# A change to a kernel

A Trainium2 kernel in raw Bass. Each change is traced through the code before it is run; then its result is given, and at the end why.

## The inputs

From the reference program:

~~~python
kernel_name = 'mk_seq_postln_d1_jaxref_r4_5ff36b'
~~~

The reference program's inputs, by name, type and shape:

~~~text
L0_attn_x: float32 [8, 512, 256]
L0_attn_W_disp: float32 [256, 256]
L0_attn_W_val: float32 [256, 256]
L0_attn_rel_pos_emb: float32 [64, 16]
L0_attn_strain_fused_w: float32 [32, 16]
L0_attn_strain_fused_b: float32 [32]
L0_attn_pos_proj_w: float32 [16, 16]
L0_attn_bond_out_w: float32 [1, 16]
L0_attn_damage_out_w: float32 [1, 16]
L0_attn_damage_out_b: float32 [1]
L0_attn_c_proj_w: float32 [256, 256]
L0_ffn_W1: float32 [1024, 256]
L0_ffn_b1: float32 [1024]
L0_ffn_W2: float32 [256, 1024]
L0_ffn_b2: float32 [256]
~~~

## The kernel

This version passes the check below. Parts that the changes do not touch are left out, as marked.

~~~python
import concourse.bass as bass
from concourse import mybir
from concourse.alu_op_type import AluOpType as ALU
from contextlib import ExitStack
ACT = mybir.ActivationFunctionType
AX_X = mybir.AxisListType.X
F32 = mybir.dt.float32
P = 128
B, T, C = 8, 512, 256
NH, HS, BD = 16, 16, 16
W = 64
FF = 4 * C
EPS = 1e-5
HPG = P // (2 * BD)
HG = NH // HPG
CC = C // P
TB = T // P
KB = T // W
MS = W // 4
SLOTS = 8
BAND = 2 * W
VW = HS + 1
FC = FF // P
HALF = 2 * P
LEAD = 6
TANH, COMBINE, MASK, MAXIMUM, EXP = 5, 7, 9, 10, 15
VALUES = 9
BANDS, STRIDE = 21, 6
TURN_O = (31, 37, 43, 47)
PROJECT = (32, 38, 44, 48)
TURN0, TURN1 = 45, 59
HIDDEN = (46, 49, 50, 51, 61, 62, 63, 64)
FEED = (53, 54, 66, 68)
NEXT_G = (55, 56, 57, 57)
G_ORDER = (2, 3, 0, 1)
HIDDEN_BANK = (1, 0, 1, 0, 0, 1, 0, 1)
FEED_BANK = (1, 0, 0, 1)
MAGIC = 1.5 * 2.0 ** 23
MASKED = -1e30
POOL_SLOTS = frozenset(w for w in range(W) if w % 4 != 3)
def on_pool(w):
    return sum(1 for v in range(w) if v in POOL_SLOTS)
NP_ = on_pool(W)
def first_token(w):
    return W - 4 - 4 * (w // 4)
def post_ln_block(nc, xT, x_rows, w_disp, w_valT, relT, strain_wT, strain_b, pos_wT, bond_w, damage_w,
                  damage_b, c_projT, w1T, b1, w2T, b2, out):
    scratch = nc.dram_tensor("band_scratch", (KB, W, NH * BAND), F32, kind="Internal").ap()
    with ExitStack() as ctx:
        def sb(name, *shape):
            return ctx.enter_context(nc.sbuf_tensor(name, list(shape), F32))
        def sem(name):
            return ctx.enter_context(nc.semaphore(name))
        ring = sb("ring", P, SLOTS, HG, T)
        G = sb("G", P, HG, W + T)
# ... lines 56 to 58 left out
        L = sb("L", P, TB * HG, 2, W, HPG)
        E_ = sb("E_", P, TB, NH, W)
        band = sb("band", P, 4, HPG, BAND)
        pt_sb = sb("pt_sb", P, 2, HPG, P)
        V1 = sb("V1", P, KB, NH, VW)
        o_sb = sb("o_sb", P, 2, C)
        oT_sb = sb("oT_sb", P, 2, CC, P)
# ... lines 66 to 68 left out
        mx = sb("mx", P, TB * NH)
# ... lines 70 to 95 left out
        def ps(name):
            return ctx.enter_context(nc.psum_tensor(name, [P, 512], F32))
        lg_ps = [ps("lg_ps0"), ps("lg_ps1")]
        lt_ps = ps("lt_ps")
        G_ps = ctx.enter_context(nc.psum_tensor("G_ps", [P, 2, T], F32))
# ... lines 101 to 109 left out
        g_full, g_evac = sem("g_full"), sem("g_evac")
# ... lines 111 to 114 left out
        tanh_done, logit_done, masked = sem("tanh_done"), sem("logit_done"), sem("masked")
        max_done, sub_done, exp_done = sem("max_done"), sem("sub_done"), sem("exp_done")
        skew_out = [sem(f"skew_out{i}") for i in range(TB)]
# ... lines 118 to 122 left out
        cp_full, sum_done, stat_done = sem("cp_full"), sem("sum_done"), sem("stat_done")
        aggr_done, ve_done, rstd_done = sem("aggr_done"), sem("ve_done"), sem("rstd_done")
        norm_done = sem("norm_done")
        xt_full, xt_evac, b2_added = sem("xt_full"), sem("xt_evac"), sem("b2_added")
        h_full, h_gelu = sem("h_full"), sem("h_gelu")
        f2_full = sem("f2_full")
        stored = sem("stored")
        def wait(eng, s, n):
            if not isinstance(n, int) or n > 0:
                eng.wait_ge(s, n)
        def batches(eng, body):
            body(0, main=True, post=False, late=False, ahead=True)
            body(1, main=True, post=True, late=False, ahead=True)
            with eng.Fori(2, B - 1) as j:
                body(j, main=True, post=True, late=True, ahead=True)
            body(B - 1, main=True, post=True, late=True, ahead=False)
            body(B, main=False, post=True, late=True, ahead=False)
            body(B + 1, main=False, post=False, late=True, ahead=False)
        def due(j, step, at, post, late):
            if post and step == at:
                return j - 1
            if late and step == at - W:
                return j - 2
            return None
        block = ctx.enter_context(nc.Block())
        @block.sync
        def _(sp):
            def load(dst, src, s):
                sp.dma_start(dst, src).then_inc(s, 16)
# ... lines 152 to 174 left out
            for a in range(2):
                sp.dma_start(zdst[:, 2 * a:2 * a + 2, :], ez.rearrange("p (a n) -> p a n", a=2)).then_inc(scratch_zero, 16)
            def body(j, main, post, late, ahead):
                if ahead:
                    wait(sp, g_full, 4 * j + 4)
                    load(xg[:], xT[bass.ds(j + 1, 1)].rearrange("a (c p) t -> p (a c) t", p=P), xg_in)
                if not (post or late):
                    sp.wait_ge(scratch_zero, 32)
                if post:
                    wait(sp, v_full, 4 * j - 4)
                    load(xv[:, :, W:W + T], xT[bass.ds(j - 1, 1)].rearrange("a (c p) t -> p (a c) t", p=P), xv_in)
                if late:
                    wait(sp, norm_done, 8 * j - 8)
                    load(out[bass.ds(j - 2, 1)].rearrange("a (n p) c -> p (a n) c", p=P), xt[:], stored)
                if post:
                    wait(sp, stored, 16 * j - 16)
                    load(xt[:], x_rows[bass.ds(j - 1, 1)].rearrange("a (n p) c -> p (a n) c", p=P), xt_in)
                    sp.wait_ge(scratch_zero, 32)
                    wait(sp, pv_done, 16 * j - 16)
                    for tb in range(TB):
                        wait(sp, exp_done, 4 * j - 4 + tb + 1)
                        for half in range(2):
                            src = E_[64 * half:64 * half + 64, tb, :, :]
                            dst = bass.AP(tensor=scratch.tensor, offset=(2 * tb + half) * W * NH * BAND + 1,
                                          ap=[[NH * BAND + 1, W], [BAND, NH], [1, W]])
                            sp.dma_start(dst, src).then_inc(skew_out[tb], 16)
                    for n in range(TB * HG):
                        tb, hg = n // HG, n % HG
                        if hg == 0:
                            sp.wait_ge(scratch_zero, 32)
                            wait(sp, skew_out[tb], 32 * j)
                        wait(sp, pt_full, 16 * j - 16 + max(n - 3, 0))
                        src = scratch[2 * tb:2 * tb + 2, :, hg * HPG * BAND:(hg + 1) * HPG * BAND]
                        load(band[:, n % 4, :, :].rearrange("p h n -> p (h n)"),
                             src.rearrange("k r n -> (k r) n"), band_in[n % 4])
# ... lines 210 to 212 left out
        def _(act):
            act.wait_ge(loads_b, 80)
            nc.scalar.mul(dbias[:, 1:2], dbias[:, 0:1], 0.5).then_inc(prep_done, 1)
            act.wait_ge(loads_c, 32)
            nc.scalar.activation(wtmp, w1[:].rearrange("p a b -> p (a b)"), ACT.Abs,
                                 accum_out=tern[:, 0:1]).then_inc(tern_sum, 1)
            act.wait_ge(tern_sum, 1)
            nc.scalar.activation(wtmp, w2[:].rearrange("p a b -> p (a b)"), ACT.Abs,
                                 accum_out=tern[:, 1:2]).then_inc(tern_sum, 1)
            def gelu(j, w):
                v = ring[:, w % SLOTS, :, first_token(w):T]
                wait(act, diff_pool, NP_ * j + on_pool(w + 1))
                wait(act, diff_dve, W * j + w + 1)
                nc.scalar.activation(v, v, ACT.Gelu, bias=posb[:, w:w + 1]).then_inc(gelu_done, 1)
            def logits_out(j, m):
                wait(act, slot_used, W * j + 4 * m + 4)
                wait(act, lt_full, 16 * j + m - 1)
                nc.scalar.copy(lg_sb[:, m % 2, :], lg_ps[m % 2][:]).then_inc(lg_evac, 1)
            def hidden_gelu(j, n):
                wait(act, h_full, 8 * j + n + 1)
                if n == 4:
                    wait(act, f2_full, 4 * j + 2)
                if n == 0:
                    wait(act, f2_full, 4 * j)
                for i in range(2):
                    f = 2 * (n % 4) + i
                    ins = nc.scalar.activation(hT[:, f, :], ms_ps[HIDDEN_BANK[n]][:, i * HALF:(i + 1) * HALF],
                                               ACT.Gelu, bias=b1_sb[:, f:f + 1])
                ins.then_inc(h_gelu, 1)
            def body(j, main, post, late, ahead):
                for step in range(W):
                    if main:
                        gelu(j, step)
                    if post and step == 0:
                        logits_out(j - 1, MS - 1)
                    if main and step % 4 == 0 and step:
                        logits_out(j, step // 4 - 1)
                    if post and step == TANH:
                        wait(act, lt_evac, 16 * j)
                        nc.scalar.activation(L[:, :, 1, :, :], L[:, :, 1, :, :], ACT.Tanh,
                                             bias=dbias[:, 1:2], scale=0.5).then_inc(tanh_done, 1)
                    if post and step == EXP:
                        wait(act, sub_done, 1 * j)
                        for tb in range(TB):
                            e = E_[:, tb, :, :].rearrange("p b c -> p (b c)")
                            nc.scalar.activation(e, e, ACT.Exp).then_inc(exp_done, 1)
                    for n in range(8):
                        if (b := due(j, step, HIDDEN[n] + 1, post, late)) is not None:
                            hidden_gelu(b, n)
            act.wait_ge(prep_done, 5)
            act.wait_ge(pos_made, 2)
            batches(act, body)
        def strain_operands(w, hg):
            k, lo = W - 1 - w, first_token(w)
            now = G[:, hg:hg + 2, W + lo:W + T] if hg else G_ps[:, :, lo:T]
            return ring[:, w % SLOTS, hg:hg + 2, lo:T], G[:, hg:hg + 2, W + lo - k:W + T - k], now
        @block.gpsimd
        def _(pool):
            nc.gpsimd.memset(ones[:], 1.0).then_inc(tern_step, 1)
            pool.wait_ge(tern_step, 1)
            nc.gpsimd.affine_select(out=ident[:], in_=ones[:], pattern=[[-1, P]], compare_op=ALU.is_equal, fill=0.0,
                                    base=0, channel_multiplier=1).then_inc(prep_done, 1)
            nc.gpsimd.memset(mask[:], 0.0).then_inc(tern_step, 1)
            pool.wait_ge(tern_step, 2)
            nc.gpsimd.affine_select(out=mask[:], in_=mask[:], pattern=[[1, W]], compare_op=ALU.is_ge, fill=MASKED,
                                    base=1 - W, channel_multiplier=1).then_inc(prep_done, 1)
            nc.gpsimd.memset(minus_half[:], -0.5).then_inc(prep_done, 1)
            nc.gpsimd.memset(V1[:, :, :, HS:VW], 1.0).then_inc(prep_done, 1)
            pool.wait_ge(prep_done, 5)
            def strain(j, w):
                if w in POOL_SLOTS:
                    wait(pool, g_evac, 4 * j + 4)
                    wait(pool, slot_used, 64 * j + w - SLOTS + 1)
                    out_w, past, now = strain_operands(w, 2)
                    nc.gpsimd.tensor_tensor(out_w, past, now, ALU.subtract).then_inc(diff_pool, 1)
            def rstd_of(j, n):
                wait(pool, ve_done, 8 * j + n + 1)
                nc.gpsimd.tensor_tensor(rstd[:, n:n + 1], ve[:, n:n + 1], minus_half[:], ALU.pow).then_inc(rstd_done, 1)
            def add_b2(j, half):
                wait(pool, xt_full, 2 * j + half + 1)
                for n in range(2):
                    ins = nc.gpsimd.tensor_tensor(xt[:, 2 * half + n, :], xt[:, 2 * half + n, :], b2_sb[:], ALU.add)
                ins.then_inc(b2_added, 1)
            def body(j, main, post, late, ahead):
                for step in range(W):
                    if main and step < W - LEAD:
                        strain(j, step + LEAD)
                    if ahead and step >= W - LEAD:
                        strain(j + 1, step + LEAD - W)
                    if post and step == MASK:
                        wait(pool, logit_done, 1 * j)
                        nc.gpsimd.tensor_tensor(E_[:, 0, :, :], E_[:, 0, :, :],
                                                mask[:].unsqueeze(1).to_broadcast([P, NH, W]),
                                                ALU.add).then_inc(masked, 1)
                    for tb in range(TB):
                        if post and step == PROJECT[tb] + 1:
                            rstd_of(j - 1, tb)
                    for half, turn in ((0, TURN0), (1, TURN1)):
                        if (b := due(j, step, turn + 1, post, late)) is not None:
                            add_b2(b, half)
                    for n in range(TB):
                        if (b := due(j, step, FEED[n] + 2, post, late)) is not None:
                            rstd_of(b, TB + n)
            pool.wait_ge(pos_made, 2)
            for w in range(LEAD):
                strain(0, w)
            batches(pool, body)
        @block.vector
        def _(dve):
            for z in (ring[0:64, 1, 0, 0:P], ring[0:16, 1, 1, 0:P], wlog[:]):
                ins = nc.vector.memset(z, 0.0)
            ins.then_inc(zeros_done, 1)
            nc.vector.memset(E_[:], 0.0).then_inc(zeros_done, 1)
            for z in (G[:, :, 0:W], xv[:, :, 0:W], lg_ps[0][:], lg_ps[1][:]):
                ins = nc.vector.memset(z, 0.0)
            ins.then_inc(zeros_done, 1)
            dve.wait_ge(wc_made, 1)
            for c in range(CC):
                ins = nc.vector.tensor_copy(Wc[:, c, :, :].rearrange("p g n -> p (g n)"), ms_ps[c][:])
            ins.then_inc(wc_made, 1)
            dve.wait_ge(pos_made, 1)
            nc.vector.tensor_scalar(posb[:], lt_ps[:, 0:W], sbias[:, 0:1], None, ALU.add).then_inc(pos_made, 1)
            def ternary():
                def step(ins):
                    steps[0] += 1
                    ins.then_inc(tern_step, 1)
                    dve.wait_ge(tern_step, steps[0])
                steps = [2]
                dve.wait_ge(tern_tot, 1)
                step(nc.vector.tensor_scalar(tern[:, 2:4], o_ps[:, 0:2], 1.0 / (FF * C), 1e-8, ALU.mult, ALU.max))
                step(nc.vector.reciprocal(tern[:, 4:6], tern[:, 2:4]))
                for n, wt in enumerate((w1, w2)):
                    v = wt[:].rearrange("p a b -> p (a b)")
                    r = wtmp
                    step(nc.vector.tensor_scalar(r, v, tern[:, 4 + n:5 + n], MAGIC, ALU.mult, ALU.add))
                    step(nc.vector.tensor_scalar(r, r, MAGIC, 1.0, ALU.subtract, ALU.min))
                    step(nc.vector.scalar_tensor_tensor(out=r, in0=r, scalar=-1.0, in1=v, op0=ALU.max, op1=ALU.subtract))
                    step(nc.vector.tensor_tensor(v, v, r, ALU.add))
                nc.vector.tensor_copy(tern[:, 6:7], tern[:, 4:5]).then_inc(tern_done, 1)
            def g_copy(j):
                for n, hg in enumerate(G_ORDER):
                    wait(dve, g_full, 4 * j + n + 1)
                    if n == 0:
                        wait(dve, diff_pool, NP_ * j)
                        wait(dve, diff_dve, W * j)
                    nc.vector.tensor_copy(G[:, hg, W:W + T], g_ps[hg]).then_inc(g_evac, 1)
                wait(dve, g_evac, 4 * j + 4)
            def strain(j, w):
                wait(dve, slot_used, 64 * j + w - SLOTS + 1)
                for hg in (0,) if w in POOL_SLOTS else (0, 2):
                    out_w, past, now = strain_operands(w, hg)
                    ins = nc.vector.tensor_tensor(out_w, past, now, ALU.subtract)
                ins.then_inc(diff_dve, 1)
            def logits_turned(j, m):
                wait(dve, lt_full, 16 * j + m + 1)
                if m == 0:
                    wait(dve, logit_done, 1 * j)
                nc.vector.tensor_copy(L[:, :, :, 4 * m:4 * m + 4, :].rearrange("p g y w h -> p g y (w h)"),
                                      lt_ps[:].rearrange("p (g y r) -> p g y r", g=TB * HG, y=2)).then_inc(lt_evac, 1)
            e_rows = E_[:].rearrange("p a b c -> p (a b) c")
            def combine(j):
                wait(dve, tanh_done, 1 * j)
                for tb in range(TB):
                    wait(dve, skew_out[tb], 32 * j - 32)
                for h in range(HPG):
                    ins = nc.vector.scalar_tensor_tensor(
                        out=E_[:].rearrange("p a (g h) w -> p (a g) h w", h=HPG)[:, :, h, :], in0=L[:, :, 1, :, h],
                        scalar=-5.0, in1=L[:, :, 0, :, h], op0=ALU.mult, op1=ALU.add)
                ins.then_inc(logit_done, 1)
            def maximum(j):
                wait(dve, masked, 1 * j)
                nc.vector.tensor_reduce(mx[:], e_rows, AX_X, ALU.max).then_inc(max_done, 1)
            def less_maximum(j):
                wait(dve, max_done, 1 * j)
                nc.vector.tensor_tensor(e_rows, e_rows, mx[:].unsqueeze(2).to_broadcast([P, TB * NH, W]),
                                        ALU.subtract).then_inc(sub_done, 1)
            def values_out(j, n):
                wait(dve, v_full, 4 * j + n + 1)
                nc.vector.tensor_copy(V1[:, 2 * n:2 * n + 2, :, 0:HS].rearrange("p k h d -> p (k h) d"),
                                      ms_ps[n % 2][:].rearrange("p (k d) -> p k d", d=HS)).then_inc(v_evac, 1)
            def band_turned(j, n):
                wait(dve, pt_full, 16 * j + n + 1)
                wait(dve, pv_done, 16 * j + max(n - 1, 0))
                nc.vector.tensor_copy(pt_sb[:, n % 2, :, :].rearrange("p h t -> p (h t)"),
                                      ms_ps[n % 2][:]).then_inc(pt_evac, 1)
            def attention_out(j, tb):
                o = o_ps[:, 0:NH * VW].rearrange("p (h d) -> p h d", d=VW)
                wait(dve, pv_done, 16 * j + 4 * tb + 4)
                nc.vector.reciprocal(rden[:, tb % 2, :], o[:, :, HS]).then_inc(den_done, 1)
                wait(dve, den_done, 4 * j + tb + 1)
                wait(dve, ot_full, 4 * j + max(tb - 1, 0))
                nc.vector.tensor_tensor(o_sb[:, tb % 2, :].rearrange("p (h d) -> p h d", d=HS), o[:, :, 0:HS],
                                        rden[:, tb % 2, :].unsqueeze(2).to_broadcast([P, NH, HS]),
                                        ALU.mult).then_inc(o_norm, 1)
            def attention_turned(j, tb):
                wait(dve, ot_full, 4 * j + tb + 1)
                wait(dve, cp_full, 4 * j + max(tb - 1, 0))
                nc.vector.tensor_copy(oT_sb[:, tb % 2, :, :].rearrange("p c t -> p (c t)"),
                                      ms_ps[0][:, 0:CC * P]).then_inc(ot_evac, 1)
            def sum_and_stats(j, n, arrived, value):
                row = xt[:, n % TB, :]
                product = ms_ps[1 if n < TB else FEED_BANK[n - TB]][:, 0:C]
                wait(dve, arrived, value)
                nc.vector.tensor_tensor(row, product, row, ALU.add).then_inc(sum_done, 1)
                wait(dve, sum_done, 8 * j + n + 1)
                nc.vector.bn_stats(stats[:, n, :], row).then_inc(stat_done, 1)
                dve.wait_ge(zeros_done, 3)
                wait(dve, stat_done, 8 * j + n + 1)
                nc.vector.bn_aggr(mv[:, n, :], stats[:, n, :]).then_inc(aggr_done, 1)
                wait(dve, aggr_done, 8 * j + n + 1)
                nc.vector.tensor_scalar(ve[:, n:n + 1], mv[:, n, 1:2], EPS, None, ALU.add).then_inc(ve_done, 1)
            def normalise(j, n):
                wait(dve, rstd_done, 8 * j + n + 1)
                nc.vector.tensor_scalar(xt[:, n % TB, :], xt[:, n % TB, :], mv[:, n, 0:1], rstd[:, n:n + 1],
                                        ALU.subtract, ALU.mult).then_inc(norm_done, 1)
            def tokens_turned(j, half):
                wait(dve, xt_full, 2 * j + half + 1)
                if half:
                    wait(dve, h_full, 8 * j + 4)
                else:
                    wait(dve, h_full, 8 * j)
                nc.vector.tensor_copy(x1T[:].rearrange("p c (n t) -> p n c t", n=2),
                                      ms_ps[half][:].rearrange("p (n c t) -> p n c t", n=2, c=CC)).then_inc(xt_evac, 1)
            def body(j, main, post, late, ahead):
                for step in range(W):
                    m = step // 4
                    if ahead and step == W - LEAD:
                        g_copy(j + 1)
                    if post and step == COMBINE:
                        combine(j)
                    if post and step == 3:
                        logits_turned(j - 1, MS - 1)
                    if main and step % 4 == 3 and m:
                        logits_turned(j, m - 1)
                    for n in range(4):
                        if post and step == VALUES + 2 + 2 * n:
                            values_out(j - 1, n)
                    for tb in range(TB):
                        at = step - BANDS - STRIDE * tb
                        if post and 1 <= at < 5:
                            band_turned(j - 1, 4 * tb + at - 1)
                        if post and at == 6:
                            attention_out(j - 1, tb)
                        if post and step == TURN_O[tb] + 1:
                            attention_turned(j - 1, tb)
                    for half, turn in ((0, TURN0), (1, TURN1)):
                        if (b := due(j, step, turn + 1, post, late)) is not None:
                            tokens_turned(b, half)
                    if main and step < W - LEAD:
                        strain(j, step + LEAD)
                    if ahead and step >= W - LEAD:
                        strain(j + 1, step + LEAD - W)
                    if post and step == MAXIMUM:
                        maximum(j)
                    if post and step == MAXIMUM + 2:
                        less_maximum(j)
                    for tb in range(TB):
                        if post and step == PROJECT[tb] + 1:
                            wait(dve, xt_in, 16 * j)
                            sum_and_stats(j - 1, tb, cp_full, 4 * j - 4 + tb + 1)
                        if post and step == PROJECT[tb] + 3:
                            normalise(j - 1, tb)
                    for n in range(TB):
                        feed = FEED[n]
                        if (b := due(j, step, feed + 1, post, late)) is not None:
                            wait(dve, b2_added, 2 * b + n // 2 + 1)
                            sum_and_stats(b, TB + n, f2_full, 4 * b + n + 1)
                        if (b := due(j, step, feed + 4, post, late)) is not None:
                            normalise(b, TB + n)
                    if not (post or late) and step == 24:
                        ternary()
                        dve.wait_ge(scratch_zero, 32)
            g_copy(0)
            for w in range(LEAD):
# ... lines 487 to 489 left out
        def _(pe):
            pe.wait_ge(loads_a, 16 * (2 + 5 * HPG))
            pe.wait_ge(zeros_done, 3)
            for c in range(CC):
                for hg in range(HG):
                    ins = nc.tensor.matmul(ms_ps[c][:, hg * P:(hg + 1) * P], wd[:, hg, c * P:(c + 1) * P], bdiag,
                                           start=True, stop=True)
            ins.then_inc(wc_made, 1)
# ... lines 498 to 500 left out
            def project_g(j, hg):
                if hg == G_ORDER[0]:
                    wait(pe, xg_in, 16 * j + 16)
                if hg < 2:
                    wait(pe, diff_dve, W * j)
                else:
                    wait(pe, g_evac, 4 * j)
                    wait(pe, sum_done, 8 * j - 16 + 5 + (hg - 2))
                for c in range(CC):
                    ins = nc.tensor.matmul(g_ps[hg], Wc[:, c, hg, :], xg[:, c, :], start=(c == 0), stop=(c == CC - 1))
                ins.then_inc(g_full, 1)
            def slot_logits(j, w):
                wait(pe, gelu_done, W * j + w + 1)
                m, s = w // 4, w % 4
                if s == 0:
                    wait(pe, lg_evac, 16 * j + m - 1)
                lo = first_token(w)
                for hg in range(HG):
                    ins = nc.tensor.matmul(lg_ps[m % 2][32 * hg:32 * hg + 32, lo:T], wlog[:, s, :],
                                           ring[:, w % SLOTS, hg, lo:T], start=(s == 0), stop=(s == 3))
                ins.then_inc(slot_used, 1)
            def turn_logits(j, m):
                wait(pe, lg_evac, 16 * j + m + 1)
                wait(pe, lt_evac, 16 * j + m)
                for tb in range(TB):
                    ins = nc.tensor.transpose(lt_ps[:, tb * P:(tb + 1) * P], lg_sb[:, m % 2, tb * P:(tb + 1) * P], ident[:])
                ins.then_inc(lt_full, 1)
            def values(j, n):
                if n == 0:
                    wait(pe, xv_in, 16 * j + 16)
                if n < 2:
                    wait(pe, sum_done, 8 * j - 1 + n)
                else:
                    wait(pe, v_evac, 4 * j + n - 1)
                for i in range(2):
                    kb = 2 * n + i
                    for c in range(CC):
                        ins = nc.tensor.matmul(ms_ps[n % 2][:, i * C:(i + 1) * C], xv[:, c, W * kb:W * kb + P],
                                               wv[:, c, :], start=(c == 0), stop=(c == CC - 1))
                ins.then_inc(v_full, 1)
            def turn_band(j, n):
# ... lines 542 to 547 left out
                elif hg == 1 and tb >= 2:
                    wait(pe, sum_done, 8 * j + tb - 1)
                else:
                    wait(pe, pt_evac, 16 * j + n - 1)
# ... lines 552 to 554 left out
            def weigh_values(j, n):
# ... lines 556 to 559 left out
                if hg == 0:
                    wait(pe, o_norm, 4 * j + tb)
                for h in range(HPG):
                    for half in range(2):
                        col = (hg * HPG + h) * VW
                        ins = nc.tensor.matmul(o_ps[64 * half:64 * half + 64, col:col + VW],
                                               pt_sb[:, n % 2, h, 64 * half:64 * half + 64],
                                               V1[:, 2 * tb + half, hg * HPG + h, :], start=True, stop=True)
                ins.then_inc(pv_done, 1)
            def turn_attention(j, tb):
                wait(pe, o_norm, 4 * j + tb + 1)
                if tb < TB - 1:
                    wait(pe, pt_evac, 16 * j + 4 * tb + 7)
                else:
                    wait(pe, xt_evac, 2 * j + 1)
                for c in range(CC):
                    ins = nc.tensor.transpose(ms_ps[0][:, c * P:(c + 1) * P], o_sb[:, tb % 2, c * P:(c + 1) * P], ident[:])
                ins.then_inc(ot_full, 1)
            def project_attention(j, tb):
                wait(pe, ot_evac, 4 * j + tb + 1)
                if tb < TB - 1:
                    wait(pe, pt_evac, 16 * j + 4 * tb + 8)
                else:
                    wait(pe, h_gelu, 8 * j + 1)
                for c in range(CC):
                    ins = nc.tensor.matmul(ms_ps[1][:, 0:C], oT_sb[:, tb % 2, c, :], cp[:, c, :],
                                           start=(c == 0), stop=(c == CC - 1))
                ins.then_inc(cp_full, 1)
            def turn_tokens(j, half, ahead=False):
                wait(pe, norm_done, 8 * j + (6 if half else 2))
                if half == 0:
                    wait(pe, ot_evac, 4 * j + 3)
                else:
                    wait(pe, sum_done, 8 * j + 5)
                    if ahead:
                        wait(pe, g_evac, 4 * j + 12)
                for n in range(2):
                    for c in range(CC):
                        ins = nc.tensor.transpose(ms_ps[half][:, (n * CC + c) * P:(n * CC + c + 1) * P],
                                                  xt[:, 2 * half + n, c * P:(c + 1) * P], ident[:])
                ins.then_inc(xt_full, 1)
            def hidden(j, n, ahead=False):
                if n % 4 == 0:
                    wait(pe, xt_evac, 2 * j + n // 4 + 1)
                if n == 0:
                    wait(pe, sum_done, 8 * j + 3)
                elif n == 1:
                    wait(pe, ot_evac, 4 * j + 4)
                elif n == 2:
                    wait(pe, sum_done, 8 * j + 4)
                elif n == 4:
                    wait(pe, sum_done, 8 * j + 6)
                    if ahead:
                        wait(pe, g_evac, 4 * j + 12)
                elif n != 5:
                    wait(pe, h_gelu, 8 * j + n - 1)
                for i in range(2):
                    f = 2 * (n % 4) + i
                    for c in range(CC):
                        ins = nc.tensor.matmul(ms_ps[HIDDEN_BANK[n]][:, i * HALF:(i + 1) * HALF],
                                               w1[:, c, f * P:(f + 1) * P], x1T[:, c, :],
                                               start=(c == 0), stop=(c == CC - 1))
                ins.then_inc(h_full, 1)
            def feed_out(j, n):
                wait(pe, h_gelu, 8 * j + 4 * (n // 2) + 4)
                for f in range(FC):
                    ins = nc.tensor.matmul(ms_ps[FEED_BANK[n]][:, 0:C], hT[:, f, (n % 2) * P:(n % 2 + 1) * P], w2[:, f, :],
                                           start=(f == 0), stop=(f == FC - 1))
                ins.then_inc(f2_full, 1)
            def body(j, main, post, late, ahead):
                for step in range(W):
                    for tb in range(TB):
                        at = step - BANDS - STRIDE * tb
                        if post and 0 <= at < 4:
                            turn_band(j - 1, 4 * tb + at)
                    if main:
                        slot_logits(j, step)
                    if post and step == 1:
                        turn_logits(j - 1, MS - 1)
                    if main and step % 4 == 1 and step > 4:
                        turn_logits(j, step // 4 - 1)
                    for n in range(4):
                        if post and step == VALUES + 2 * n:
                            values(j - 1, n)
                    for tb in range(TB):
                        at = step - BANDS - STRIDE * tb
                        if post and 2 <= at < 6:
                            weigh_values(j - 1, 4 * tb + at - 2)
                        if post and step == TURN_O[tb]:
                            turn_attention(j - 1, tb)
                        if post and step == PROJECT[tb]:
                            project_attention(j - 1, tb)
                    if post and step == TURN0:
                        turn_tokens(j - 1, 0)
                    for n in range(8):
                        if (b := due(j, step, HIDDEN[n], post, late)) is not None:
                            hidden(b, n, ahead)
                    for n in range(4):
                        if (b := due(j, step, FEED[n], post, late)) is not None:
                            feed_out(b, n)
                        if ahead and step == NEXT_G[n]:
                            project_g(j + 1, G_ORDER[n])
                    if post and step == TURN1:
                        turn_tokens(j - 1, 1, ahead)
                    if not (post or late) and step == 52:
                        pe.wait_ge(tern_done, 1)
                    if not (post or late) and step == 12:
                        pe.wait_ge(g_evac, HG)
                        pe.wait_ge(tern_sum, 2)
                        nc.tensor.matmul(o_ps[:, 0:2], ones[:], tern[:, 0:2], start=True, stop=True).then_inc(tern_tot, 1)
            for hg in G_ORDER:
                project_g(0, hg)
            pe.wait_ge(prep_done, 5)
            pe.wait_ge(loads_b, 80)
            batches(pe, body)
def kernel(**inputs):
# ... lines 676 to 679 left out
    def t(name):
        return np.ascontiguousarray(np.asarray(inputs[name]).T)
# ... lines 682 to 701 left out
    args = [nc.dram_tensor(f"in_{n}", a.shape, mybir.dt.from_np(a.dtype), kind="ExternalInput").ap()
            for n, a in data.items()]
    result = nc.dram_tensor("out_0", (B, T, C), F32, kind="ExternalOutput").ap()
# ... lines 705 to 708 left out
~~~

## The check

Each version is built for the chip and then run in the instruction-level simulator with its race detector on. The run must end, and the outputs must be finite and agree with the reference within bounds. A version can fail by a data race, a semaphore race, a deadlock, NaN or inf, wrong values, a read of memory that it has not written, or a refusal by the build. The simulator fills memory that was never written with NaN and refuses most reads of bytes that still belong to an earlier tile. The race detector takes semaphore waits and drains, with what follows from them, as order. Queue order serves between TensorE's matmuls and transposes, except in the row-tile case below; on another engine it does not order a compute instruction's write after an earlier compute instruction's read, whatever the distance. It also counts as data races, when nothing orders them, two engines on one PSUM bank and 32-partition quadrant, reads included; two matmuls from different row tiles of one tiling mode into one bank and quadrant; and two Pool instructions in which different Q7 cores both read or both write the same 16 partitions, the cores being counted from each operand's start partition. A wait on an engine's compute instruction covers its earlier compute instructions. Most reads of SBUF or PSUM bytes last written under another tensor's name are refused, padding included.

## Change 1, to the kernel above

~~~diff
--- before.py
+++ after.py
@@ -22,19 +22,24 @@
 VW = HS + 1
 FC = FF // P
 HALF = 2 * P
+GELU_LEAD = 2
 LEAD = 6
-TANH, COMBINE, MASK, MAXIMUM, EXP = 5, 7, 9, 10, 15
-VALUES = 9
-BANDS, STRIDE = 21, 6
-TURN_O = (31, 37, 43, 47)
-PROJECT = (32, 38, 44, 48)
-TURN0, TURN1 = 45, 59
-HIDDEN = (46, 49, 50, 51, 61, 62, 63, 64)
-FEED = (53, 54, 66, 68)
+TANH, MASK, EXP = 4, 9, 16
+COMBINE = (6, 7, 8, 8)
+MAXIMUM = (10, 11, 12, 13)
+LESS = (11, 12, 13, 14)
+VALUES = (12, 14, 16, 18)
+BANDS, STRIDE = 22, 6
+TURN_O = (32, 38, 44, 48)
+PROJECT = (33, 39, 45, 49)
+TURN = (46, 63)
+HIDDEN = (47, 50, 51, 53, 65, 66, 67, 69)
+FEED = (59, 61, 70, 72)
 NEXT_G = (55, 56, 57, 57)
 G_ORDER = (2, 3, 0, 1)
 HIDDEN_BANK = (1, 0, 1, 0, 0, 1, 0, 1)
 FEED_BANK = (1, 0, 0, 1)
+HIDDEN_LAG = 1
 MAGIC = 1.5 * 2.0 ** 23
 MASKED = -1e30
 POOL_SLOTS = frozenset(w for w in range(W) if w % 4 != 3)
@@ -241,8 +246,10 @@
                 ins.then_inc(h_gelu, 1)
             def body(j, main, post, late, ahead):
                 for step in range(W):
-                    if main:
-                        gelu(j, step)
+                    if main and step < W - GELU_LEAD:
+                        gelu(j, step + GELU_LEAD)
+                    if ahead and step >= W - GELU_LEAD:
+                        gelu(j + 1, step + GELU_LEAD - W)
                     if post and step == 0:
                         logits_out(j - 1, MS - 1)
                     if main and step % 4 == 0 and step:
@@ -252,15 +259,17 @@
                         nc.scalar.activation(L[:, :, 1, :, :], L[:, :, 1, :, :], ACT.Tanh,
                                              bias=dbias[:, 1:2], scale=0.5).then_inc(tanh_done, 1)
                     if post and step == EXP:
-                        wait(act, sub_done, 1 * j)
                         for tb in range(TB):
+                            wait(act, sub_done, TB * j - TB + tb + 1)
                             e = E_[:, tb, :, :].rearrange("p b c -> p (b c)")
                             nc.scalar.activation(e, e, ACT.Exp).then_inc(exp_done, 1)
                     for n in range(8):
-                        if (b := due(j, step, HIDDEN[n] + 1, post, late)) is not None:
+                        if (b := due(j, step, HIDDEN[n] + HIDDEN_LAG, post, late)) is not None:
                             hidden_gelu(b, n)
             act.wait_ge(prep_done, 5)
             act.wait_ge(pos_made, 2)
+            for w in range(GELU_LEAD):
+                gelu(0, w)
             batches(act, body)
         def strain_operands(w, hg):
             k, lo = W - 1 - w, first_token(w)
@@ -300,18 +309,18 @@
                     if ahead and step >= W - LEAD:
                         strain(j + 1, step + LEAD - W)
                     if post and step == MASK:
-                        wait(pool, logit_done, 1 * j)
+                        wait(pool, logit_done, HPG * j)
                         nc.gpsimd.tensor_tensor(E_[:, 0, :, :], E_[:, 0, :, :],
                                                 mask[:].unsqueeze(1).to_broadcast([P, NH, W]),
                                                 ALU.add).then_inc(masked, 1)
                     for tb in range(TB):
                         if post and step == PROJECT[tb] + 1:
                             rstd_of(j - 1, tb)
-                    for half, turn in ((0, TURN0), (1, TURN1)):
-                        if (b := due(j, step, turn + 1, post, late)) is not None:
+                    for half in range(2):
+                        if (b := due(j, step, TURN[half] + 1, post, late)) is not None:
                             add_b2(b, half)
                     for n in range(TB):
-                        if (b := due(j, step, FEED[n] + 2, post, late)) is not None:
+                        if (b := due(j, step, FEED[n] + 3, post, late)) is not None:
                             rstd_of(b, TB + n)
             pool.wait_ge(pos_made, 2)
             for w in range(LEAD):
@@ -366,25 +375,24 @@
             def logits_turned(j, m):
                 wait(dve, lt_full, 16 * j + m + 1)
                 if m == 0:
-                    wait(dve, logit_done, 1 * j)
+                    wait(dve, logit_done, HPG * j)
                 nc.vector.tensor_copy(L[:, :, :, 4 * m:4 * m + 4, :].rearrange("p g y w h -> p g y (w h)"),
                                       lt_ps[:].rearrange("p (g y r) -> p g y r", g=TB * HG, y=2)).then_inc(lt_evac, 1)
-            e_rows = E_[:].rearrange("p a b c -> p (a b) c")
-            def combine(j):
-                wait(dve, tanh_done, 1 * j)
-                for tb in range(TB):
-                    wait(dve, skew_out[tb], 32 * j - 32)
-                for h in range(HPG):
-                    ins = nc.vector.scalar_tensor_tensor(
-                        out=E_[:].rearrange("p a (g h) w -> p (a g) h w", h=HPG)[:, :, h, :], in0=L[:, :, 1, :, h],
-                        scalar=-5.0, in1=L[:, :, 0, :, h], op0=ALU.mult, op1=ALU.add)
-                ins.then_inc(logit_done, 1)
-            def maximum(j):
-                wait(dve, masked, 1 * j)
-                nc.vector.tensor_reduce(mx[:], e_rows, AX_X, ALU.max).then_inc(max_done, 1)
-            def less_maximum(j):
-                wait(dve, max_done, 1 * j)
-                nc.vector.tensor_tensor(e_rows, e_rows, mx[:].unsqueeze(2).to_broadcast([P, TB * NH, W]),
+            def combine(j, h):
+                if h == 0:
+                    wait(dve, tanh_done, 1 * j)
+                    for tb in range(TB):
+                        wait(dve, skew_out[tb], 32 * j - 32)
+                nc.vector.scalar_tensor_tensor(
+                    out=E_[:].rearrange("p a (g h) w -> p (a g) h w", h=HPG)[:, :, h, :], in0=L[:, :, 1, :, h],
+                    scalar=-5.0, in1=L[:, :, 0, :, h], op0=ALU.mult, op1=ALU.add).then_inc(logit_done, 1)
+            def maximum(j, tb):
+                wait(dve, masked if tb == 0 else logit_done, 1 * j if tb == 0 else HPG * j)
+                nc.vector.tensor_reduce(mx[:, tb * NH:(tb + 1) * NH], E_[:, tb, :, :], AX_X, ALU.max).then_inc(max_done, 1)
+            def less_maximum(j, tb):
+                wait(dve, max_done, TB * j - TB + tb + 1)
+                nc.vector.tensor_tensor(E_[:, tb, :, :], E_[:, tb, :, :],
+                                        mx[:, tb * NH:(tb + 1) * NH].unsqueeze(2).to_broadcast([P, NH, W]),
                                         ALU.subtract).then_inc(sub_done, 1)
             def values_out(j, n):
                 wait(dve, v_full, 4 * j + n + 1)
@@ -438,14 +446,17 @@
                     m = step // 4
                     if ahead and step == W - LEAD:
                         g_copy(j + 1)
-                    if post and step == COMBINE:
-                        combine(j)
+                    for h in range(HPG):
+                        if post and step == COMBINE[h]:
+                            combine(j, h)
                     if post and step == 3:
                         logits_turned(j - 1, MS - 1)
-                    if main and step % 4 == 3 and m:
+                    if main and step == 8:
+                        logits_turned(j, 0)
+                    if main and step % 4 == 3 and m > 1:
                         logits_turned(j, m - 1)
                     for n in range(4):
-                        if post and step == VALUES + 2 + 2 * n:
+                        if post and step == VALUES[n] + 1:
                             values_out(j - 1, n)
                     for tb in range(TB):
                         at = step - BANDS - STRIDE * tb
@@ -455,17 +466,18 @@
                             attention_out(j - 1, tb)
                         if post and step == TURN_O[tb] + 1:
                             attention_turned(j - 1, tb)
-                    for half, turn in ((0, TURN0), (1, TURN1)):
-                        if (b := due(j, step, turn + 1, post, late)) is not None:
+                    for half in range(2):
+                        if (b := due(j, step, TURN[half] + 1, post, late)) is not None:
                             tokens_turned(b, half)
                     if main and step < W - LEAD:
                         strain(j, step + LEAD)
                     if ahead and step >= W - LEAD:
                         strain(j + 1, step + LEAD - W)
-                    if post and step == MAXIMUM:
-                        maximum(j)
-                    if post and step == MAXIMUM + 2:
-                        less_maximum(j)
+                    for tb in range(TB):
+                        if post and step == MAXIMUM[tb]:
+                            maximum(j, tb)
+                        if post and step == LESS[tb]:
+                            less_maximum(j, tb)
                     for tb in range(TB):
                         if post and step == PROJECT[tb] + 1:
                             wait(dve, xt_in, 16 * j)
@@ -474,10 +486,10 @@
                             normalise(j - 1, tb)
                     for n in range(TB):
                         feed = FEED[n]
-                        if (b := due(j, step, feed + 1, post, late)) is not None:
+                        if (b := due(j, step, feed + 2, post, late)) is not None:
                             wait(dve, b2_added, 2 * b + n // 2 + 1)
                             sum_and_stats(b, TB + n, f2_full, 4 * b + n + 1)
-                        if (b := due(j, step, feed + 4, post, late)) is not None:
+                        if (b := due(j, step, feed + 5, post, late)) is not None:
                             normalise(b, TB + n)
                     if not (post or late) and step == 24:
                         ternary()
@@ -505,7 +517,7 @@
                     wait(pe, diff_dve, W * j)
                 else:
                     wait(pe, g_evac, 4 * j)
-                    wait(pe, sum_done, 8 * j - 16 + 5 + (hg - 2))
+                    wait(pe, h_gelu, 8 * j - 16 + 3 + (hg - 2))
                 for c in range(CC):
                     ins = nc.tensor.matmul(g_ps[hg], Wc[:, c, hg, :], xg[:, c, :], start=(c == 0), stop=(c == CC - 1))
                 ins.then_inc(g_full, 1)
@@ -585,20 +597,18 @@
                     ins = nc.tensor.matmul(ms_ps[1][:, 0:C], oT_sb[:, tb % 2, c, :], cp[:, c, :],
                                            start=(c == 0), stop=(c == CC - 1))
                 ins.then_inc(cp_full, 1)
-            def turn_tokens(j, half, ahead=False):
-                wait(pe, norm_done, 8 * j + (6 if half else 2))
+            def turn_tokens(j, half):
+                wait(pe, norm_done, 8 * j + 2 * half + 2)
                 if half == 0:
                     wait(pe, ot_evac, 4 * j + 3)
                 else:
                     wait(pe, sum_done, 8 * j + 5)
-                    if ahead:
-                        wait(pe, g_evac, 4 * j + 12)
                 for n in range(2):
                     for c in range(CC):
                         ins = nc.tensor.transpose(ms_ps[half][:, (n * CC + c) * P:(n * CC + c + 1) * P],
                                                   xt[:, 2 * half + n, c * P:(c + 1) * P], ident[:])
                 ins.then_inc(xt_full, 1)
-            def hidden(j, n, ahead=False):
+            def hidden(j, n):
                 if n % 4 == 0:
                     wait(pe, xt_evac, 2 * j + n // 4 + 1)
                 if n == 0:
@@ -609,8 +619,6 @@
                     wait(pe, sum_done, 8 * j + 4)
                 elif n == 4:
                     wait(pe, sum_done, 8 * j + 6)
-                    if ahead:
-                        wait(pe, g_evac, 4 * j + 12)
                 elif n != 5:
                     wait(pe, h_gelu, 8 * j + n - 1)
                 for i in range(2):
@@ -620,12 +628,16 @@
                                                w1[:, c, f * P:(f + 1) * P], x1T[:, c, :],
                                                start=(c == 0), stop=(c == CC - 1))
                 ins.then_inc(h_full, 1)
-            def feed_out(j, n):
-                wait(pe, h_gelu, 8 * j + 4 * (n // 2) + 4)
-                for f in range(FC):
+            def feed_out(j, n, part, ahead):
+                if part == 0:
+                    wait(pe, h_gelu, 8 * j + 4 * (n // 2) + 4)
+                if part == 0 and n < 2 and ahead:
+                    wait(pe, g_evac, 4 * j + 9 + n)
+                for f in range(part * FC // 2, (part + 1) * FC // 2):
                     ins = nc.tensor.matmul(ms_ps[FEED_BANK[n]][:, 0:C], hT[:, f, (n % 2) * P:(n % 2 + 1) * P], w2[:, f, :],
                                            start=(f == 0), stop=(f == FC - 1))
-                ins.then_inc(f2_full, 1)
+                if part:
+                    ins.then_inc(f2_full, 1)
             def body(j, main, post, late, ahead):
                 for step in range(W):
                     for tb in range(TB):
@@ -639,7 +651,7 @@
                     if main and step % 4 == 1 and step > 4:
                         turn_logits(j, step // 4 - 1)
                     for n in range(4):
-                        if post and step == VALUES + 2 * n:
+                        if post and step == VALUES[n]:
                             values(j - 1, n)
                     for tb in range(TB):
                         at = step - BANDS - STRIDE * tb
@@ -649,18 +661,18 @@
                             turn_attention(j - 1, tb)
                         if post and step == PROJECT[tb]:
                             project_attention(j - 1, tb)
-                    if post and step == TURN0:
-                        turn_tokens(j - 1, 0)
+                    for half in range(2):
+                        if (b := due(j, step, TURN[half], post, late)) is not None:
+                            turn_tokens(b, half)
                     for n in range(8):
                         if (b := due(j, step, HIDDEN[n], post, late)) is not None:
-                            hidden(b, n, ahead)
+                            hidden(b, n)
                     for n in range(4):
-                        if (b := due(j, step, FEED[n], post, late)) is not None:
-                            feed_out(b, n)
+                        for part in range(2):
+                            if (b := due(j, step, FEED[n] + part, post, late)) is not None:
+                                feed_out(b, n, part, ahead)
                         if ahead and step == NEXT_G[n]:
                             project_g(j + 1, G_ORDER[n])
-                    if post and step == TURN1:
-                        turn_tokens(j - 1, 1, ahead)
                     if not (post or late) and step == 52:
                         pe.wait_ge(tern_done, 1)
                     if not (post or late) and step == 12:
~~~

### Trace

1. Hunks in order.
 - Constants: `GELU_LEAD = 2`; TANH 4, EXP 16; per-part tuples COMBINE, MAXIMUM, LESS and VALUES; BANDS, TURN_O and PROJECT one step later; TURN (46, 63); HIDDEN and FEED moved; `HIDDEN_LAG`.
 - ACT: gelu runs two slots ahead; exp waits `sub_done` per tb.
 - Pool: `logit_done` counted `HPG * j`; `add_b2` follows TURN; rstd at FEED+3.
 - DVE: combine split by h, maximum and less_maximum by tb (E_, mx, `logit_done`, `max_done`, `sub_done`); `logits_turned(j, 0)` at step 8; feed sum at +2 and normalise at +5.
 - PE: `project_g` hg 2, 3 wait `h_gelu` instead of `sum_done`; `turn_tokens` and `hidden` lose their `g_evac` wait; `feed_out` splits in two parts and gains a `g_evac` wait.
 Partly left out: kernel, turn_band, weigh_values; also lines 101 to 109, which bind `g_ps` and `ms_ps`.

2. Gelu lead. At step s ACT runs `gelu(j, s+2)`; slot s+2 is written at DVE/Pool step s-4. At steps 62 and 63, `gelu(j+1, 0)` and `(1)` need strains made at steps 58 and 59 after `g_copy(j+1)`. That copy needs PE steps 55 to 57, which need ACT only up to step 54. `logits_out(j-1, 15)` at step 0 needs slot 63, whose gelu is at ACT step 61. The prologue runs gelu(0,0) and (0,1) once, and body B-1 has `ahead` False, so each slot is done once. The counts `W * j + w + 1` keep their order.

3. Combine. HPG = 128/32 = 4. Four instructions each add 1, so after batch argument j the count is 4j, and Pool and `logits_turned` wait `HPG * j`. Could h = 1..3 overwrite E_ while the skew DMA still reads it? The h = 0 call waits `skew_out[tb]` at 32j-32 for all tb earlier on the same queue. L needs `tanh_done`, itself after `lt_evac` 16j. At step 8 combine h = 2 and 3 stand before `logits_turned(j, 0)`, whose wait on 4j protects L from being overwritten; `m > 1` stops a second m = 0 call at step 7. PE `turn_logits(j, 1)` at step 9 waits `lt_evac` 16j+1, supplied at step 8.

4. Softmax parts. For j = 1: Pool masks E_[:, 0] after `logit_done` 4; maximum(0) waits `masked` 1, and tb 1..3 wait `logit_done` 4. Step 11 runs less(0), waiting `max_done` 1, then maximum(1). Step 12 runs less(1) on 2, then maximum(2). Step 14 runs less(3) on 4. In general `TB*j - TB + tb + 1` matches, and exp on the same value of `sub_done` matches tb. Is mx rewritten while an old less_maximum reads it? sub_done → exp_done → skew DMA → `skew_out` waited in combine orders it. Shapes are [P,16,64] reduced to [P,16], and a [P,16,1] broadcast: legal SBUF operands. `e_rows` has no remaining printed use.

5. Does `project_g` overwrite a live bank now? The old wait for hg 2 was `sum_done` 5, feed 0, FEED_BANK 1; for hg 3 it was 6, feed 1, bank 0. The old schedule is consistent only with g_ps[2] on ms_ps[1] and g_ps[3] on ms_ps[0]. In body j, `project_g(j+1)` now runs at 55 and 56, before FEED 59. The last occupants are hidden 2 (bank 1, step 51) and hidden 3 (bank 0, step 53). The waits are 8(j+1)-16+3 = 8(j-1)+3 and +4: gelus 2 and 3 of batch j-1. Each covers its bank. For body 0 the values are -5 and -4, both skipped; no hidden exists yet.

6. Feed after G. feed_out(b=j-1, n) waits `g_evac` 4j+5+n. g_copy(j+1) brings the count to 4j+5 after hg 2 and 4j+6 after hg 3, matching banks 1 and 0. With `ahead` False no project_g exists. Those copies are at DVE step 58, not behind the sums of feeds 0 and 1 (61 and 63), so no cycle. In body 0 there is no feed; values(0, n) in body 1 has no positive wait, but slot_logits(1, 0) earlier on PE waits for gelu, hence for strain, hence for all four `g_evac`.

7. Removed `g_evac` waits. `turn_tokens(1)` at 63 uses bank 1 and waits `sum_done` 8j+5, after feed 0, which stood behind hg 2's evacuation. hidden 4 on bank 0 waits `sum_done` 8j+6, after feed 1 and hg 3. hidden 5 on bank 1 follows hidden 4's wait `xt_evac` 2j+2. Banks 0 and 1 are closed.

8. Split accumulation. FC = 8: f 0..3, then 4..7. Does a start on the same bank fall between? Feed 0 at 59/60 on bank 1: next bank-1 user is step 63. Feed 1 at 61/62 on bank 0: next is hidden 4 at 65. Feeds 2 and 3 land on steps 6/7 and 8/9 of the next body, between hidden 7 (step 5) and values (12). The Trainium skill says a second first_mm in a bank clears bits; none intervenes. `f2_full` increments only after part 1, so readers see the finished sum.

9. values: n = 0 waits `sum_done` 8j-1 (feed 2, bank 0, DVE step 8), n = 1 waits 8j (feed 3, bank 1, step 10). values 3 at 18 is evacuated at 19, before the bands at 22. Bands, turns and projections all shift by one, so their relative order holds; turn_band's unseen waits are not judged.

10. Middle chain: turn_tokens(0) at 46 needs `norm_done` 8j+2 (step 42) and `ot_evac` 4j+3 (DVE 45). hidden 0 at 47 needs sum 3 (46); project 3 at 49 needs gelu 0 (48); hidden 1 at 50 needs ot 4 (49); hidden 2 needs sum 4 (50). turn_tokens(1) needs `norm_done` 8j+4, which is n = 3 (step 52); n = 4 and 5 only touch rows 0 and 1, so 6 is unnecessary. x1T half 1 waits `h_full` 8j+4.

11. Late chain and deadlock. Pool step 0: add_b2 half 1 (xt_full from PE 63), then rstd 5 (ve at DVE 63). DVE normalises 4 to 7 at steps 0, 2, 11 and 13 need Pool rstd at 62, 0, 9 and 11, whose ve come at DVE 61, 63, 8 and 10. Order stays ascending in n, so counts hold. SP waits `norm_done` 8j-8, met at step 13, before x_rows (needed at 34) and before exp-driven DMAs at 16. hidden_gelu 4 waits f2_full 4j+2, protecting hT; it is supplied at PE 62. No cycle appears. Body B+1 runs the late parts of batch B-1 only.

12. Weighing: the riskiest access is project_g into the shared banks ahead of the feeds; `wait(pe, h_gelu, 8 * j - 16 + 3 + (hg - 2))` and the feed's `wait(pe, g_evac, 4 * j + 9 + n)` close it. The forecast is a pass, with residual doubt over unseen bank bindings.

Verdict before the run: it passes the check (chance of passing: 87 in 100).

### Result

The version passed the check.

## Why change 1 passed

A near version deadlocked:

~~~text
DeadlockException: Deadlock detected!
simulate(): machine quiescent with 7 timeline(s) still parked — deadlock:
  Core 0: PE waits for DVE, DVE waits for PE.
  The program has branches, so an instruction said to be still to come may never run.
  Core 0: PE is stuck at I-5821 (EventSemaphore, just before kernel.py:608): norm_done (Sem153) is 4 and must be >= 6. DVE I-3280 (TensorScalarPtr, kernel.py:434) would add 1, but comes 5 instructions after I-8235, where DVE is stuck; 27 more instructions would add to it.
[cut]
~~~

From that version to this one:

~~~diff
--- before.py
+++ after.py
@@ -599,5 +599,5 @@
                 ins.then_inc(cp_full, 1)
             def turn_tokens(j, half):
-                wait(pe, norm_done, 8 * j + (6 if half else 2))
+                wait(pe, norm_done, 8 * j + 2 * half + 2)
                 if half == 0:
                     wait(pe, ot_evac, 4 * j + 3)
~~~

It holds most narrowly at `turn_tokens`. Half 1 now runs at PE step 63 of body j, for batch b = j - 1, and waits `norm_done` 8b + 4. Its transposes read `xt` rows 2 and 3, normalised by n = 2 and n = 3 (the latter at DVE step 52). n = 4 and n = 5 touch only rows 0 and 1.

The near version waited for 8b + 6 there. Normalises 4 and 5 run at `feed + 5` = 64 and 66, so steps 0 and 2 of the next body. At step 0 DVE first calls `tokens_turned(b, 1)`, which waits `xt_full` 2b + 2, the increment of the `turn_tokens` call that is waiting. The message fits b = 0: `norm_done (Sem153) is 4 and must be >= 6`, with the supplying DVE TensorScalarPtr behind the instruction where DVE is stuck. That this is the `xt_full` 2 wait is likely; the cut message does not name it.

In the earlier passing kernel the 6 was harmless: normalises 4 and 5 ran at 57 and 58, before TURN1 = 59 and `tokens_turned` at 60. The deciding rule comes from the code and the message: a queue executes its waits in order, so a wait must not need an increment behind a wait on itself.

On a chip. No chip run of this version is shown, and a pass in the simulator leaves that open.

The trace in hindsight. The forecast was right. Step 10 decided it: "`norm_done` 8j+4, which is n = 3 (step 52)", with 6 unnecessary; it did not notice that 6 would deadlock.

Step 2 is false: "need ACT only up to step 54". PE step 57 calls `slot_logits(j, 57)`, whose gelu is at ACT step 55, and `turn_logits(j, 13)`, which waits `lg_evac` 16j + 14 from ACT step 56. Still before 62, so no cycle.

Step 6 is false: "values(0, n) in body 1 has no positive wait". n = 0 waits `xv_in` 16, and n = 2 and 3 wait `v_evac` 1 and 2; only the `sum_done` waits, -1 and 0, are skipped.

Steps 5 to 7 infer the left-out `g_ps` and `ms_ps` bindings. The pass settles the doubt over them for the simulator.

To carry over. When a step table moves work across a loop-body boundary, recheck every old wait count on the moved call: find which later instruction supplies it, and whether that one stands behind a wait on the moved call itself. Then recount the smallest value that the rows read actually need.
